# A change to a kernel

A Trainium2 kernel in raw Bass for eight cores. Each change is traced through the code before it is run; then its result is given, and at the end why.

## The inputs

From the reference program:

~~~python
kernel_name = 'mk_recurrent_d1_jaxref_r8_6a5a20'
~~~

The reference program's inputs, by name, type and shape, before any split over the cores:

~~~text
L0_attn_hidden_states: float32 [4, 1024, 256]
L0_attn_Wq: float32 [256, 2048]
L0_attn_bq: float32 [2048]
L0_attn_Wcmp: float32 [256, 1]
L0_attn_bcmp: float32 [1]
L0_attn_Wk: float32 [256, 128]
L0_attn_bk: float32 [128]
L0_attn_Wv: float32 [256, 128]
L0_attn_bv: float32 [128]
L0_attn_Wlk: float32 [256, 2048]
L0_attn_blk: float32 [2048]
L0_attn_Wlv: float32 [256, 2048]
L0_attn_blv: float32 [2048]
L0_attn_qn_w: float32 [128]
L0_attn_kn_w: float32 [128]
L0_attn_Wo: float32 [2048, 256]
L0_attn_bo: float32 [256]
L0_ffn_W1: float32 [1024, 256]
L0_ffn_W2: float32 [256, 1024]
L0_ffn_W3: float32 [1024, 256]
~~~

## The kernel

This version passes the check below. Parts that the changes do not touch are left out, as marked.

~~~python
from contextlib import ExitStack
import concourse.bass as bass
from concourse import mybir
F32, F16, BF16 = mybir.dt.float32, mybir.dt.float16, mybir.dt.bfloat16
ALU, ACT, AX = mybir.AluOpType, mybir.ActivationFunctionType, mybir.AxisListType
B, S, HID, NH, D, FF = 4, 1024, 256, 16, 128, 1024
CORES = 8
PARTS = CORES // B
P = 128
RATIO, TOPK = 4, 8
HALF = D // 4
ROT = 2 * HALF
KC = HID // P
NT = S // P
OWN = S // PARTS
QT = OWN // P
KVR = OWN + P
KT = KVR // P
KV0 = S - KVR
C = S // RATIO
CT = P // RATIO
CPAD = C - QT * CT
FC = FF // P
W = 512
TILES = NH * QT
K0, Q, K1, V0, V1 = range(5)
KSPLIT, VSPLIT = KVR // 2, 3 * P
PIECE = {K0: (1, 0, KSPLIT), Q: (0, P, OWN), K1: (1, KSPLIT, KVR - KSPLIT),
         V0: (2, 0, VSPLIT), V1: (2, VSPLIT, KVR - VSPLIT)}
# ... lines 30 to 36 stand in the diff
FWHT_SCALE = float(FF) ** -0.5
EXP = ACT.Exp
LOG_EXP = "natural_log_exp_and_others"
def layout(parts):
# ... lines 41 to 45 left out
SM, SM_COLS = layout((("wk", KC * D), ("wv", KC * D), ("bv", 2 * D), ("bo", HID), ("wcmp", HID), ("bias", NH * 4),
                      ("bk", 1), ("bk_turned", 1), ("bcmp", 1), ("qw", 1), ("kw", 1)))
CS, CS_COLS = layout((("ident", P), ("group", CT), ("had", P)))
BF, BF_COLS = layout((("ident", P), ("mask_l", 2 * 2 * P), ("mask_s", QT * C)))
TAB = KVR + C
# ... lines 51 to 57 left out
START, LAST = -1, TILES + LAG_PV + 1
# ... lines 59 to 63 left out
HW = OWN // HALVES
HT = HW // P
GROUP = ((0, 4), (4, 8), (8, 12), (12, 14), (14, 16))
def timetable():
    jobs = {m: [] for m in range(START - 1, LAST)}
# ... lines 69 to 72 left out
        jobs[m].sort(key=lambda j: (j[0] not in SUMMED, j[0] not in (V0, V1), j[1], j[0]))
    jobs[START - 1] = [(i, 0) for i in (K0, K1, Q, SK0, SK1, SQ)] + [(K0, 1), (Q, 1), (SK0, 1), (V0, 0)]
    for kind, steps in STEPS.items():
# ... lines 76 to 82 left out
BUTTERFLY_STEPS = (5, 8, 11, 14, 17, 19)
# ... lines 84 to 89 left out
def program(nc, x, xown, wqkv, wo, w1t, w3t, w2t, small, consts, spread, tables, masks, out):
    ctx = ExitStack()
    with ctx:
        def sb(name, shape, dt):
            return ctx.enter_context(nc.sbuf_tensor(name, shape, dt))
        def bank(name):
            return ctx.enter_context(nc.psum_tensor(name, [P, W], F32))
        def sem(name):
            return ctx.enter_context(nc.semaphore(name))
# ... lines 99 to 102 left out
        stg = [sb("stage0", [P, KC * FF], F32), sb("stage1", [P, KC * FF], F32)]
        xio = stg[0][:, 0:QT * HID].rearrange("p (t h) -> p t h", t=QT)
# ... lines 105 to 118 left out
        def ctx_of(u, cols):
            return by_heads[u // (NH // 2)][:, u % (NH // 2), cols]
        first, _ = layout((("x", NT * HID), ("cos", TAB), ("sin", TAB)))
# ... lines 122 to 124 left out
        xnh, xnl = sb("xnh", [P, KC, KVR], F16), sb("xnl", [P, KC, KVR], F16)
        WST = 3
        wst_ = sb("wst", [P, WST * 3 * KC * D], F32)
        wst = wst_[:, :].rearrange("p (u a k d) -> p u a k d", u=WST, a=3, k=KC)
        wch, wcl = sb("wch", [P, 2, 3, KC, D], F16), sb("wcl", [P, 2, 3, KC, D], F16)
        bvh = sb("bvh", [P, NH], F32)
# ... lines 131 to 137 stand in the diff
        sq = scratch[:, 3 * PROJ_COLS:4 * PROJ_COLS]
        rk = sb("rk", [P, 2, KSPLIT], F32)
        RB = 3
        rq, nrq = sb("rq", [P, RB, QT], F32), sb("nrq", [P, RB, QT], F32)
# ... lines 142 to 148 stand in the diff
        c_spread = scrap("spread", CT)
        c_lw = scrap("lw", CT).rearrange("p (r t) -> p r t", r=RATIO)
        c_gm, c_gs, c_gr = scrap("gm", CT), scrap("gs", CT), scrap("gr", CT)
        c_bd = scrap("bd").rearrange("p (t c) -> p t c", t=NT)
# ... lines 153 to 170 stand in the diff
        def cst(name, rows=slice(0, P)):
            a, b = CS[name]
            return cs[rows, a:b]
        ident = cst("ident")
        wk = par("wk").rearrange("p (k d) -> p k d", k=KC)
        wv = par("wv").rearrange("p (k d) -> p k d", k=KC)
        bias = par("bias")
        def head_bias(u, i, rows=slice(0, P)):
            return bias[rows, u * 4 + i:u * 4 + i + 1]
        J = [bank("proj0"), bank("proj1"), bank("proj2")]
# ... lines 181 to 186 stand in the diff
        x_in = [sem("x_in0"), sem("x_in1"), sem("x_in2")]
        w_in = [sem("w_in%d" % i) for i in range(WST)]
        w2_in, wo_in, xr_in, o_out = sem("w2_in"), sem("wo_in"), sem("xr_in"), sem("o_out")
        stage_in = [sem("stage_in%d" % i) for i in range(2)]
        set_done, cos_ready, tabk_ready, tabq_ready = (
            sem("set_done"), sem("cos_ready"), sem("tabk_ready"), sem("tabq_ready"))
        had_step, had_done = sem("had_step"), sem("had_done")
        stage_hi, stage_lo, bv_done = sem("stage_hi"), sem("stage_lo"), sem("bv_done")
        ln_stats, ln_aggr, ln_log, ln_rstd, xn_rows = (
            sem("ln_stats"), sem("ln_aggr"), sem("ln_log"), sem("ln_rstd"), sem("xn_rows"))
        xt_done, xth_done, xtl_done = sem("xt_done"), sem("xth_done"), sem("xtl_done")
        lg_done, lt_done, c_step, lw_sub, lw_exp, lw_done, wt_done, bd_done, ent_done, ent_copied = (
            sem("lg_done"), sem("lt_done"), sem("c_step"), sem("lw_sub"), sem("lw_exp"), sem("lw_done"),
            sem("wt_done"), sem("bd_done"), sem("ent_done"), sem("ent_copied"))
        ck_done, cv_done, ck_sq, ck_ss, ck_log, ck_rstd, ck_step, comp_done = (
            sem("ck_done"), sem("cv_done"), sem("ck_sq"), sem("ck_ss"), sem("ck_log"), sem("ck_rstd"),
            sem("ck_step"), sem("comp_done"))
        wqk_hi, wqk_lo, wv_hi, wv_lo = sem("wqk_hi"), sem("wqk_lo"), sem("wv_hi"), sem("wv_lo")
        proj_done, proj_used, square_done, v_done = (
            sem("proj_done"), sem("proj_used"), sem("square_done"), sem("v_done"))
        k_log, q_log, krstd_done, q_rstd, qrstd_done = (
            sem("k_log"), sem("q_log"), sem("krstd_done"), sem("q_rstd"),
            sem("qrstd_done"))
        sum_done, k_norm, lo_done = sem("sum_done"), sem("k_norm"), sem("lo_done")
        hi_done = {K0: sem("k0_hi_done"), Q: sem("q_hi_done"), K1: sem("k1_hi_done")}
# ... lines 212 to 224 stand in the diff
            return CPAD + CT * (t + 1)
        def split_tile(m):
            return divmod(m, QT)
        def low_place(u, i):
            return u * ROPED + ((K0, Q, K1) if u else (K0, K1, Q)).index(i)
        def k_place(u, i):
            return u * 2 + (K0, K1).index(i)
        ROWS = ((KV0 // P, KV0 // P + 4), (KV0 // P + 4, NT), (0, KV0 // P))
        GROUPS = ((3, 4, 5, 6), (7,), (0, 1, 2))
        STAGED = ((w1t, w1h, w1l, 0), (w3t, w3h, w3l, 1))
        SCH = KC * FF // W
        PREP = {m: n * SCH + i for n, steps in enumerate(PREP_STEPS) for i, m in enumerate(steps)}
        def staged_parts(n):
            _, h, l, buf = STAGED[n // SCH]
            cols = slice(n % SCH * W, (n % SCH + 1) * W)
            flat = "p a b -> p (a b)"
            return h[:, :, :].rearrange(flat)[:, cols], l[:, :, :].rearrange(flat)[:, cols], \
                stg[buf][:, n % SCH * W:(n % SCH + 1) * W]
        CONTEXT_AFTER = {u * QT + QT - 1: u for u in range(NH - 1)} | {(NH - 1) * QT + t: NH - 1 + t for t in range(QT)}
# ... lines 244 to 249 stand in the diff
        block = ctx.enter_context(nc.Block())
        @block.sync
        def _(sp):
            def load_rows(n):
                a, b = ROWS[n]
                sp.dma_start(xrow[:, a:b, :],
                             x[a * P:b * P, :].rearrange("(t p) h -> p t h", p=P)).then_inc(x_in[n], 16)
            def load_head(u):
                if u >= WST:
                    sp.wait_ge(wqk_lo, u - WST + 1)
                    sp.wait_ge(wv_lo, u - WST + 1)
                sp.dma_start(wst[:, u % WST, :, :, :].rearrange("p a k d -> p (a k d)"),
                             wqkv[u * P:u * P + P, :]).then_inc(w_in[u % WST], 16)
            def load_staged(n):
                src, _, _, buf = STAGED[n]
                sp.dma_start(stg[buf][:, :], src).then_inc(stage_in[n], 16)
            load_rows(0)
            sp.dma_start(cs[:, :], consts).then_inc(consts_in, 16)
            load_rows(1)
            load_rows(2)
            load_head(0)
            sp.dma_start(sml[:, :], small).then_inc(small_in, 16)
            sp.dma_start(cos_in[0:ROT, :], tables[0:ROT, :]).then_inc(tables_in, 16)
            sp.dma_start(sin_in[:, :], tables[ROT:2 * ROT, :]).then_inc(tables_in, 16)
            load_staged(0)
            load_head(1)
            sp.dma_start(c_spread, spread).then_inc(spread_in, 16)
# ... lines 277 to 291 stand in the diff
            sp.wait_ge(o_out, 16 * QT)
        @block.gpsimd
        def _(pool):
            def weights_low(u, v):
                pool.wait_ge(wv_hi if v else wqk_hi, u + 1)
                which = slice(2, 3) if v else slice(0, 2)
                flat = "p a k d -> p (a k d)"
                pool.tensor_tensor(wcl[:, u % 2, which, :, :].rearrange(flat),
                                   wst[:, u % WST, which, :, :].rearrange(flat),
                                   wch[:, u % 2, which, :, :].rearrange(flat),
                                   ALU.subtract).then_inc(wv_lo if v else wqk_lo, 1)
            def rope_sum(u, i):
                pool.wait_ge(proj_used, PIECES[i, u] + 1)
                pool.tensor_tensor(rot[0:ROT, u % 2, AT[i]], rot[0:ROT, u % 2, AT[i]], rot2[:, AT[i]],
                                   ALU.add).then_inc(sum_done, 1)
            def k_scale(u, i):
                pool.wait_ge(krstd_done, k_place(u, i) + 1)
                pool.wait_ge(sum_done, low_place(u, i) + 1)
                pool.tensor_tensor(rot[:, u % 2, AT[i]], rot[:, u % 2, AT[i]], rk[:, int(i == K1), :],
                                   ALU.mult).then_inc(k_norm, 1)
            def low(u, i):
                isk, a, n = PIECE[i]
                h, l = ((qh, ql), (kh, kl))[isk]
                cols = slice(a, a + n) if isk else slice(0, OWN)
# ... lines 316 to 327 stand in the diff
                pool.wait_ge(s_done, (len(GROUP) - 2) * QT + t + 1)
                pool.tensor_tensor(sums[:, t, :], sums[:, t, :], gate[:, t, :], ALU.mult).then_inc(z_done, 1)
                pool.wait_ge(z_done, t + 1)
                pool.tensor_tensor(xio[:, t, :], xio[:, t, :], sums[:, t, :], ALU.add).then_inc(base_done, 1)
            def staged_low(n):
                h, l, src = staged_parts(n)
                pool.wait_ge(stage_hi, n + 1)
                pool.tensor_tensor(l, src, h, ALU.subtract).then_inc(stage_lo, 1)
            def hadamard_stage(n, minus):
                src, dst = stg[n % 2], stg[1 - n % 2]
                r = (1 << n) * HID
                a = src[:, :].rearrange("p (g two r) -> p g two r", two=2, r=r)
                o = dst[:, :].rearrange("p (g two r) -> p g two r", two=2, r=r)
                if n:
                    pool.wait_ge(had_step, 2 * n)
                else:
                    pool.wait_ge(w2_in, 16)
                    pool.wait_ge(stage_lo, 2 * SCH)
                if minus:
                    pool.tensor_tensor(o[:, :, 1, :], a[:, :, 0, :], a[:, :, 1, :], ALU.subtract).then_inc(had_step, 1)
                else:
                    pool.tensor_tensor(o[:, :, 0, :], a[:, :, 0, :], a[:, :, 1, :], ALU.add).then_inc(had_step, 1)
# ... lines 350 to 359 left out
            pool.memset(eps_c[:, 0:1], LN_EPS)
            pool.memset(eps_c[:, 1:2], RMS_EPS)
            pool.memset(eps_c[:, 2:3], RMS_EPS * D).then_inc(set_done, 1)
            pool.memset(ones_f[:, :], 1.0).then_inc(set_done, 1)
# ... lines 364 to 370 stand in the diff
            pool.tensor_scalar(tabc[:, 0, :], cos_in[:, :], par("qw"), None, ALU.mult).then_inc(tabq_ready, 1)
            pool.tensor_scalar(tabs[0:ROT, :], sin_in[:, :], par("qw", slice(0, ROT)), None,
                               ALU.mult).then_inc(tabq_ready, 1)
            staged_low(0)
# ... lines 375 to 383 left out
            low(0, Q)
            weights_low(0, 1)
            rope_sum(1, K0)
            for n in range(2, SCH):
# ... lines 388 to 395 stand in the diff
                            do[task](u)
                if (n := PREP.get(m)) is not None:
                    staged_low(n)
                if m in BUTTERFLY_STEPS:
                    hadamard_stage(*divmod(BUTTERFLY_STEPS.index(m), 2))
                for kind, n in JOBS.get(m - 1, ()):
                    if kind == WOUT and n // QT == len(GROUP) - 2:
                        base(n % QT)
        @block.scalar
        def _(act):
            def weights_high(u, v):
                act.wait_ge(w_in[u % WST], 16 * (u // WST + 1))
                if u >= 2:
                    act.wait_ge(proj_done, PLACE[V1 if v else K1, u - 2] + 1)
                which = slice(2, 3) if v else slice(0, 2)
                flat = "p a k d -> p (a k d)"
                act.activation(wch[:, u % 2, which, :, :].rearrange(flat), wst[:, u % WST, which, :, :].rearrange(flat),
                               ACT.Copy).then_inc(wv_hi if v else wqk_hi, 1)
            def squares(u, i):
                act.wait_ge(proj_done, PLACE[i, u] + 1)
                isk, _, n = PIECE[i]
                act.activation(sq[:, AT[i]], bank_of(i, u)[:, 0:n], ACT.Square,
                               bias=head_bias(u, isk)).then_inc(square_done, 1)
# ... lines 419 to 426 stand in the diff
                act.wait_ge(proj_done, PLACE[kind, u] + 1)
                if n >= 2:
                    act.wait_ge(k_norm, n - 1)
                act.activation(to, bank_of(kind, u)[:, 0:KSPLIT], ACT.Ln, bias=eps_c[:, 1:2],
                               scale=1.0 / D).then_inc(k_log, 1)
                act.wait_ge(k_log, n + 1)
                act.activation(to, to, EXP, scale=-0.5).then_inc(krstd_done, 1)
            def q_factors(u):
                act.wait_ge(proj_done, PLACE[SQ, u] + 1)
                act.activation(nrq[:, u % RB, :], bank_of(SQ, u)[:, 0:QT], ACT.Ln,
                               bias=eps_c[:, 2:3]).then_inc(q_log, 1)
                act.wait_ge(q_log, u + 1)
                act.activation(rq[:, u % RB, :], nrq[:, u % RB, :], EXP, scale=-0.5).then_inc(q_rstd, 1)
            def q_negate(u):
                act.wait_ge(q_rstd, u + 1)
                act.activation(nrq[:, u % RB, :], rq[:, u % RB, :], ACT.Copy, scale=-1.0).then_inc(qrstd_done, 1)
            def exps(m):
# ... lines 444 to 459 stand in the diff
                act.activation(w2f[:, 2 * n:2 * n + 2, :].rearrange("p a b -> p (a b)"), bank_of(HAD, n)[:, :],
                               ACT.Copy).then_inc(had_done, 1)
            steps = [0]
            def logistic(to, of, scale, done):
                act.activation(to, of, EXP, scale=-scale).then_inc(logistic_step, 1)
                act.wait_ge(logistic_step, steps[0] + 1)
                act.activation(to, to, ACT.Ln, bias=ones_f[:, 0:1]).then_inc(logistic_step, 1)
                act.wait_ge(logistic_step, steps[0] + 2)
                act.activation(to, to, EXP, scale=-1.0).then_inc(done, 1)
                steps[0] += 2
            def hidden_gate(n):
# ... lines 471 to 474 left out
                logistic(f_th[:, n % 2, :], bank_of(FFU, n)[:, 0:HW], 1.0, th_done)
            def output_gate(t):
                place = PLACE[DOWN, t]
                act.wait_ge(proj_done, place + 1)
# ... lines 479 to 497 stand in the diff
                act.activation(h, src, ACT.Copy).then_inc(stage_hi, 1)
            def norm_factors(n):
                a, b = GROUPS[n][0], GROUPS[n][-1] + 1
                act.wait_ge(ln_aggr, sum(len(g) for g in GROUPS[:n + 1]))
                act.activation(lnr[:, a:b], lnm[:, a:b, 1], ACT.Ln, bias=eps_c[:, 0:1]).then_inc(ln_log, 1)
                act.wait_ge(ln_log, n + 1)
                act.activation(lnr[:, a:b], lnr[:, a:b], EXP, scale=-0.5).then_inc(ln_rstd, 1)
            def rows_high(n):
                g, k = divmod(n, KC)
                act.wait_ge(xt_done, n + 1)
                cols = slice(0, W) if g == 0 else slice(W, KVR)
                act.activation(xnh[:, k, cols], (SC, T)[g][k][:, 0:cols.stop - cols.start],
                               ACT.Copy).then_inc(xth_done, 1)
            def block_exp():
                act.wait_ge(lw_sub, 1)
                act.activation(c_lw[:, :, :], c_lw[:, :, :], EXP).then_inc(lw_exp, 1)
            def copy_entries():
                act.wait_ge(ent_done, 2)
                act.activation(c_ent[:, :, :].rearrange("p k c -> p (k c)"), T[1][:, :],
                               ACT.Copy).then_inc(ent_copied, 1)
# ... lines 518 to 538 left out
            act.activation(tabc[:, 1, :], cos_in[:, :], ACT.Copy, scale=par("kw")).then_inc(tabk_ready, 1)
            act.activation(tabs[ROT:2 * ROT, :], sin_in[:, :], ACT.Copy,
                           scale=par("kw", slice(0, ROT))).then_inc(tabk_ready, 1)
# ... lines 542 to 549 left out
            act.activation(bvh[:, :], bias[:, 2:NH * 4:4], ACT.Copy, scale=0.5).then_inc(bv_done, 1)
# ... lines 551 to 556 left out
            q_negate(0)
            squares(1, Q)
            compressed_norms()
            k_factors(1, K0)
# ... lines 561 to 568 stand in the diff
                    now = lambda task: m == step_of(task, u)
                    if now("weights qk high"):
                        weights_high(u, 0)
                    if now("factors K1"):
# ... lines 573 to 579 left out
                for kind, n in JOBS[m]:
                    if kind in (V0, V1):
                        v_rows(n, kind)
                    elif kind in (K0, Q, K1):
                        squares(n, kind)
                    elif kind not in (WOUT, *SUMMED):
                        {HAD: hadamard_rows, FFU: hidden_gate, DOWN: output_gate}[kind](n)
                if (n := CONTEXT_AFTER.get(m - LAG_PV)) is not None:
                    context(n)
                for u in range(NH):
                    if m == step_of("negated Q", u):
                        q_negate(u)
                if (n := PREP.get(m)) is not None:
                    staged_high(n)
# ... lines 594 to 601 stand in the diff
                isk, a, n = PIECE[i]
                if u == 0:
                    dve.wait_ge(tabk_ready if isk else tabq_ready, 2)
                dve.wait_ge(square_done, low_place(u, i) + 1)
# ... lines 606 to 609 left out
                bank_, pos = bank_of(i, u), slice(a, a + n)
                dve.scalar_tensor_tensor(rot[:, u % 2, AT[i]], bank_[:, 0:n], head_bias(u, isk), tabc[:, isk, pos],
                                         ALU.add, ALU.mult)
                for to, of in ((0, HALF), (HALF, 0)):
                    at = slice(isk * ROT + of, isk * ROT + of + HALF)
                    ins = dve.scalar_tensor_tensor(
                        rot2[to:to + HALF, AT[i]], bank_[of:of + HALF, 0:n], head_bias(u, 3 * isk, at),
                        tabs[at, pos], ALU.add, ALU.mult)
                ins.then_inc(proj_used, 1)
            def high(u, i):
                isk, a, n = PIECE[i]
                if isk:
                    dve.wait_ge(k_norm, k_place(u, i) + 1)
                else:
# ... lines 624 to 629 stand in the diff
                dve.wait_ge(scores_done, m + 1)
                if t == 0:
                    dve.wait_ge(qrstd_done, u + 1)
                by_itself(dve)
                dve.max(st[:, i, 0:TOPK], SC[i][:, 0:ns]).then_inc(top8_done, 1)
                dve.tensor_tensor_reduce(sloc[:, i, :], SC[i][:, C:W], mask_l[:, min(t, 1), :],
                                         1.0, -3.0e38, ALU.add, ALU.max, st[:, i, 8:9]).then_inc(locmax_done, 1)
            def mark(m):
                t, i = m % QT, m % 2
                ns = sparse_cols(t)
                dve.wait_ge(top8_done, m + 1)
                by_itself(dve)
                dve.match_replace(marked[:, i, 0:ns], st[:, i, 0:TOPK], SC[i][:, 0:ns], PICKED)
            def shift(m):
                (u, t), i = split_tile(m), m % 2
                dve.wait_ge(locmax_done, m + 1)
                dve.tensor_scalar(nm[:, i, :], st[:, i, 0:9:8], 0.1 * NEG, nrq[:, u % RB, t:t + 1], ALU.max,
                                  ALU.mult).then_inc(max_done, 1)
            def select(m):
# ... lines 649 to 655 stand in the diff
                dve.wait_ge(sum_sel, m + 1)
                dve.tensor_scalar(den[:, i, :], den[:, i, :], DEN_MIN, 2.0, ALU.max, ALU.mult).then_inc(den_done, 1)
            def factors(m):
                dve.wait_ge(den_done, m + 1)
                dve.reciprocal(rden[:, m % QT, :], den[:, m % 2, :]).then_inc(sel_done, 1)
# ... lines 661 to 668 left out
            def normalise_rows(n):
                dve.wait_ge(ln_rstd, n + 1)
                for t in GROUPS[n]:
                    dve.tensor_scalar(xrow[:, t, :], xrow[:, t, :], lnm[:, t, 0:1], lnr[:, t:t + 1], ALU.subtract,
                                      ALU.mult).then_inc(xn_rows, 1)
            def rows_low(n):
                g, k = divmod(n, KC)
                dve.wait_ge(xth_done, n + 1)
                cols = slice(0, W) if g == 0 else slice(W, KVR)
# ... lines 678 to 706 left out
            def block_diagonal():
                dve.wait_ge(wt_done, 1)
                dve.tensor_tensor(c_bd[:, :, :], X[:, WT].rearrange("p (t o) -> p t o", o=1).broadcast_to([P, NT, CT]),
                                  cst("group").rearrange("p (o c) -> p o c", o=1).broadcast_to([P, NT, CT]),
                                  ALU.mult).then_inc(bd_done, 1)
            ends = slice(KVR, TAB)
            two = "p a b -> p (a b)"
            def rotate_entries():
                dve.wait_ge(tabk_ready, 2)
                dve.wait_ge(ck_sq, 1)
                dve.scalar_tensor_tensor(c_t1[:, :], SC[0][:, 0:C], par("bk"), tabc[:, 1, ends], ALU.add,
                                         ALU.mult).then_inc(ck_step, 1)
                for to, of in ((0, HALF), (HALF, 0)):
                    at = slice(ROT + of, ROT + of + HALF)
                    ins = dve.scalar_tensor_tensor(c_t2[to:to + HALF, :], SC[0][of:of + HALF, 0:C], par("bk_turned", at),
                                                   tabs[at, ends], ALU.add, ALU.mult)
                ins.then_inc(ck_step, 1)
                dve.wait_ge(ck_step, 2)
                dve.tensor_tensor(c_t1[0:ROT, :], c_t1[0:ROT, :], c_t2[:, :], ALU.add).then_inc(ck_step, 1)
            def compressed_keys():
                dve.wait_ge(ck_rstd, 1)
                dve.wait_ge(ck_step, 3)
                dve.tensor_tensor(c_t1[:, :], c_t1[:, :], c_rk[:, :], ALU.mult).then_inc(ck_step, 1)
                dve.wait_ge(ck_step, 4)
                dve.tensor_copy(ckh[:, :], c_t1[:, :]).then_inc(ck_step, 1)
                dve.wait_ge(ck_step, 5)
# ... lines 733 to 740 stand in the diff
                if n:
                    dve.wait_ge(hid_done, n)
                dve.tensor_tensor(f_a[:, :], f_th[:, n % 2, :], bank_[:, 0:HW], ALU.mult).then_inc(gate_done, 1)
                dve.wait_ge(gate_done, n + 1)
                if n >= FC and n % FC == 0:
                    dve.wait_ge(proj_done, PLACE[DOWN, n // FC * HT - 1] + 1)
                dve.tensor_tensor(hid[:, n % FC, :], f_a[:, :], bank_[:, HW:2 * HW], ALU.mult).then_inc(hid_done, 1)
            def gating(t):
                dve.wait_ge(fth_done, t + 1)
                dve.scalar_tensor_tensor(gate[:, t, :], bank_of(DOWN, t)[:, 0:HID], FWHT_SCALE, f_g[:, :], ALU.mult,
                                         ALU.mult).then_inc(y_done, 1)
            def attention_sum(n):
# ... lines 753 to 757 left out
                dve.tensor_tensor(sums[:, t, :], bank_of(WOUT, n)[:, 0:HID], before, ALU.add).then_inc(s_done, 1)
# ... lines 759 to 784 left out
            high(0, K1)
            high(0, Q)
            rope(1, K0)
            rotate_entries()
# ... lines 789 to 794 stand in the diff
                    select(m - LAG_SEL)
                if new:
                    top8(m)
                if sel:
                    guard(m - LAG_SEL)
                if new:
                    mark(m)
                if sel:
                    factors(m - LAG_SEL)
                if new:
                    shift(m)
                for u in range(NH):
                    if u and m == step_of("high K0", u):
                        high(u, K0)
                        high(u, Q)
                for kind, n in JOBS[m]:
                    if kind in (K0, Q, K1):
# ... lines 812 to 817 stand in the diff
                    result(t - 1)
            result(QT - 1)
        @block.tensor
        def _(pe):
            def split_product(out_, lhs, rhs, start, stop):
                pairs = ((lhs[0], rhs[0]), (lhs[0], rhs[1]), (lhs[1], rhs[0]))
                for n, (l, r) in enumerate(pairs):
                    ins = pe.matmul(out_, l, r, start=start and n == 0, stop=stop and n == 2)
                return ins
            def project(u, i):
# ... lines 828 to 832 left out
                if what < 2:
                    for k in range(KC):
                        ins = split_product(bank_[:, 0:n], (wch[:, b, what, k, :], wcl[:, b, what, k, :]),
                                            (xnh[:, k, a:a + n], xnl[:, k, a:a + n]), k == 0, k == KC - 1)
                else:
                    for r in range(n // P):
                        rows = slice(a + r * P, a + r * P + P)
                        for k in range(KC):
                            ins = split_product(bank_[:, r * P:r * P + P], (xnh[:, k, rows], xnl[:, k, rows]),
# ... lines 842 to 848 left out
            def q_sums(u, kind):
                bank_ = turn_of(kind, u)
                pe.wait_ge(square_done, low_place(u, Q) + 1)
                for t in range(QT):
                    a = AT[Q].start + t * P
                    ins = pe.matmul(bank_[:, t:t + 1], sq[:, a:a + P], ones_f[:, 0:1], start=True, stop=True)
                ins.then_inc(proj_done, 1)
            def scores(m):
                (u, t), i, b = split_tile(m), m % 2, m // QT % 2
                ns = sparse_cols(t)
# ... lines 859 to 861 left out
                    pe.wait_ge(scores_used, m - 1)
                rows = slice(t * P, t * P + P)
                q = (qh[:, b, rows], ql[:, b, rows])
                split_product(SC[i][:, 0:ns], q, (ckh[:, 0:ns], ckl[:, 0:ns]), True, False)
# ... lines 866 to 895 stand in the diff
                pe.wait_ge(xn_rows, sum(len(q) for q in GROUPS[:g + 1]))
                for r, t in enumerate(GROUPS[g]):
                    ins = pe.transpose((SC, T)[g][k][:, r * P:r * P + P], xrow[:, t, k * P:k * P + P], ident)
                ins.then_inc(xt_done, 1)
            def turn_logits():
                pe.wait_ge(lg_done, NT)
                for r in range(RATIO):
                    ins = pe.matmul(X[0:CT, r * NT:r * NT + NT], cs[:, CS["ident"][0] + r:CS["ident"][1]:RATIO],
                                    c_lg[:, :], start=True, stop=True)
                ins.then_inc(lt_done, 1)
            def weights_by_row():
                pe.wait_ge(spread_in, 16)
                pe.wait_ge(lw_done, 1)
                for r in range(RATIO):
                    ins = pe.matmul(X[:, WT], c_spread[:, r * P:r * P + P], c_lw[:, r, :], start=(r == 0),
                                    stop=(r == RATIO - 1))
                ins.then_inc(wt_done, 1)
            def entries(tiles):
                pe.wait_ge(bd_done, 1)
                for t in tiles:
                    for k in range(KC):
                        a = k * C + t * CT
                        ins = pe.matmul(T[1][:, a:a + CT], xrow[:, t, k * P:k * P + P], c_bd[:, t, :], start=True,
                                        stop=True)
                ins.then_inc(ent_done, 1)
            def compressed_keys():
                pe.wait_ge(ent_copied, 1)
                for k in range(KC):
                    ins = pe.matmul(SC[0][:, 0:C], wk[:, k, :], c_ent[:, k, :], start=(k == 0), stop=(k == KC - 1))
                ins.then_inc(ck_done, 1)
            def compressed_values():
                for e in range(C // P):
                    for k in range(KC):
                        ins = pe.matmul(SC[1][:, e * D:e * D + D], c_ent[:, k, e * P:e * P + P], wv[:, k, :],
# ... lines 930 to 949 left out
            def up(n):
# ... lines 951 to 955 left out
                rows = slice(P + half * HW, P + half * HW + HW)
                for i, (wh, wl) in enumerate(((w1h, w1l), (w3h, w3l))):
                    for k in range(KC):
                        ins = split_product(bank_[:, i * HW:i * HW + HW], (wh[:, k, hcol], wl[:, k, hcol]),
                                            (xnh[:, k, rows], xnl[:, k, rows]), k == 0, k == KC - 1)
                ins.then_inc(proj_done, 1)
            def down(t):
                bank_ = turn_of(DOWN, t)
                rows = slice(t % HT * P, t % HT * P + P)
                pe.wait_ge(hid_done, (t // HT + 1) * FC)
                pe.wait_ge(had_done, KC * FF // W)
                for j in range(FC):
                    ins = pe.matmul(bank_[:, 0:HID], hid[:, j, rows], w2f[:, j, :], start=(j == 0), stop=(j == FC - 1))
                ins.then_inc(proj_done, 1)
            def attention_out(n):
# ... lines 971 to 973 left out
                rows = slice(t * P, t * P + P)
# ... lines 975 to 978 left out
                for h in range(a, b):
                    ins = pe.matmul(bank_[:, 0:HID], ctx_of(h, rows), wof[:, h, :], start=(h == a), stop=(h == b - 1))
# ... lines 981 to 1014 left out
            for m in range(START, LAST):
                if m == -1:
                    pe.wait_ge(comp_done, 1)
                    pe.wait_ge(masks_in, 16)
                    scores(0)
                if m == 0:
                    pe.wait_ge(comp_done, 2)
                for kind, n in JOBS[m]:
                    if kind in PIECE:
                        project(n, kind)
                    elif kind in SUMMED:
                        (q_sums if kind == SQ else k_sums)(n, kind)
                    else:
# ... lines 1028 to 1035 stand in the diff
    import numpy as np
    f4 = np.float32
    rows = np.roll(np.arange(S), OWN * (PARTS - 1 - part))
    inv = f4(1) / (10000.0 ** (np.arange(HALF) * (2.0 / ROT))).astype(f4)
    where = np.concatenate([rows[KV0:], rows[RATIO - 1::RATIO]]).astype(f4)
# ... lines 1041 to 1044 left out
    def put(name, v):
        a, _ = CS[name]
# ... lines 1047 to 1068 left out
    spread = np.concatenate([(p == RATIO * e.T + r).astype(f4) for r in range(RATIO)], 1)
    return out, spread, tables, masks
def kernel(**inputs):
# ... lines 1072 to 1076 left out
    rows = lambda w: np.ascontiguousarray(w.reshape(-1, P, w.shape[1]).transpose(1, 0, 2).reshape(P, -1))
# ... lines 1078 to 1094 left out
    for core in range(CORES):
        b, part = divmod(core, PARTS)
        consts, spread, tables, masks = shape_constants(part)
# ... lines 1098 to 1106 left out
~~~

## The check

Each version is built for the chip and then run in the instruction-level simulator with its race detector on. The run must end, and the outputs must be finite and agree with the reference within bounds. A version can fail by a data race, a semaphore race, a deadlock, NaN or inf, wrong values, a read of memory that it has not written, or a refusal by the build. The simulator fills memory that was never written with NaN and refuses most reads of bytes that still belong to an earlier tile. The race detector takes semaphore waits and drains, with what follows from them, as order. Queue order serves between TensorE's matmuls and transposes, except in the row-tile case below; on another engine it does not order a compute instruction's write after an earlier compute instruction's read, whatever the distance. It also counts as data races, when nothing orders them, two engines on one PSUM bank and 32-partition quadrant, reads included; two matmuls from different row tiles of one tiling mode into one bank and quadrant; and two Pool instructions in which different Q7 cores both read or both write the same 16 partitions, the cores being counted from each operand's start partition. A wait on an engine's compute instruction covers its earlier compute instructions. Most reads of SBUF or PSUM bytes last written under another tensor's name are refused, padding included.

## Change 1, to the kernel above

~~~diff
--- before.py
+++ after.py
@@ -30,7 +30,7 @@
 AT = {K0: slice(0, KSPLIT), K1: slice(KSPLIT, KVR), Q: slice(KVR, KVR + OWN)}
 ROPED = 3
 PROJ_COLS = KVR + OWN
-LAG_EXP, LAG_SEL, LAG_SCALE, LAG_TURN, LAG_PV = 1, 2, 3, 4, 5
+LAG_EXP, LAG_SEL, LAG_SPLIT, LAG_PV = 1, 2, 3, 5
 RMS_EPS, LN_EPS, DEN_MIN = 1e-6, 1e-5, 1e-9
 NEG = -1e30
 PICKED = 1e30
@@ -131,7 +131,7 @@
         qh, ql = sb("qh", [P, 2, OWN], F16), sb("ql", [P, 2, OWN], F16)
         kh, kl = sb("kh", [P, 2, KVR], F16), sb("kl", [P, 2, KVR], F16)
         VB = 3
-        vf = sb("vf", [P, VB, KT, D], F32)
+        vh, vl = sb("vh", [P, VB, KT, D], F16), sb("vl", [P, VB, KT, D], F16)
         scratch = sb("scratch", [P, 4 * PROJ_COLS], F32)
         rot = scratch[:, 0:2 * PROJ_COLS].rearrange("p (b c) -> p b c", b=2)
         rot2 = scratch[0:ROT, 2 * PROJ_COLS:3 * PROJ_COLS]
@@ -142,7 +142,7 @@
         lns, lnm, lnr = sb("lns", [P, NT, 6], F32), sb("lnm", [P, NT, 2], F32), sb("lnr", [P, NT], F32)
         early, _ = layout((("dot", 2 * HID), ("bd", NT * CT), ("ent", KC * C), ("sq", C), ("rk", C),
                            ("t1", C), ("t2", C), ("lw", RATIO * NT), ("lg", NT), ("gm", NT), ("gs", NT), ("gr", NT),
-                           ("spread", RATIO * P)))
+                           ("spread", RATIO * P), ("cv", C // P * D)))
         def scrap(name, rows=P):
             return ctx_b[0:rows, early[name][0]:early[name][1]]
         c_dot, c_lg = scrap("dot").rearrange("p (b h) -> p b h", b=2), scrap("lg")
@@ -153,18 +153,22 @@
         c_ent = scrap("ent").rearrange("p (k c) -> p k c", k=KC)
         c_sq, c_rk, c_t1, c_t2 = scrap("sq"), scrap("rk"), scrap("t1"), scrap("t2", ROT)
         ckh, ckl = sb("ckh", [P, C], F16), sb("ckl", [P, C], F16)
-        cvf = sb("cvf", [P, C // P, D], F32)
+        c_cv = scrap("cv").rearrange("p (e d) -> p e d", e=C // P)
+        cvh, cvl = sb("cvh", [P, C // P, D], F16), sb("cvl", [P, C // P, D], F16)
         sloc = sb("sloc", [P, 2, 2 * P], F32)
         marked = sb("marked", [P, 2, C], F32)
         es = sb("es", [P, 2, C], F32)
         st = sb("st", [P, 2, 10], F32)
         nm = sb("nm", [P, 2, 2], F32)
         den, rden = sb("den", [P, 2, 2], F32), sb("rden", [P, 4, 2], F32)
-        prob = sb("prob", [P, 4, W], F32)
-        pt = sb("pt", [P, 2, W], F32)
+        PB, TB = 3, 3
+        prob = sb("prob", [P, PB, W], F32)
+        halves = sb("halves", [P, QT, 2, W], F16)
+        pt = sb("pt", [P, TB, 2, W // P, P], F16)
         hid = sb("hid", [P, FC, HW], F32)
         f_th, f_a = sb("f_th", [P, 2, HW], F32), sb("f_a", [P, HW], F32)
-        f_g, f_z = sb("f_g", [P, HID], F32), sb("f_z", [P, QT, HID], F32)
+        f_g = sb("f_g", [P, HID], F32)
+        f_z = hid[:, 0:QT, :]
         def par(name, rows=slice(0, P)):
             a, b = SM[name]
             return sml[rows, a:b]
@@ -181,6 +185,7 @@
         SC = [bank("score0"), bank("score1")]
         T = [bank("turn0"), bank("turn1")]
         X = bank("context")
+        CX = [X, T[0]]
         LG, WT = slice(0, RATIO * NT), slice(RATIO * NT, RATIO * NT + NT)
         consts_in, small_in, tables_in, spread_in, masks_in = (
             sem("consts_in"), sem("small_in"), sem("tables_in"), sem("spread_in"), sem("masks_in"))
@@ -212,13 +217,15 @@
         scores_done, scores_used, top8_done, locmax_done, max_done, exp_done = (
             sem("scores_done"), sem("scores_used"), sem("top8_done"), sem("locmax_done"), sem("max_done"),
             sem("exp_done"))
-        sum_sel, den_done, sel_done, p_ready, turned, pt_ready, pv_done, ctx_done = (
-            sem("sum_sel"), sem("den_done"), sem("sel_done"), sem("p_ready"), sem("turned"), sem("pt_ready"),
+        sum_sel, den_done, sel_done, p_high, p_ready, pv_done, ctx_done = (
+            sem("sum_sel"), sem("den_done"), sem("sel_done"), sem("p_high"), sem("p_ready"),
             sem("pv_done"), sem("ctx_done"))
+        turned = [sem("turned%d" % i) for i in range(TB)]
+        v_high = sem("v_high")
         th_done, gate_done, hid_done = sem("th_done"), sem("gate_done"), sem("hid_done")
         fth_done, y_done, s_done, z_done, base_done, tile_done = (
             sem("fth_done"), sem("y_done"), sem("s_done"), sem("z_done"), sem("base_done"), sem("tile_done"))
-        psc_ready, logistic_step = sem("psc_ready"), sem("logistic_step")
+        logistic_step = sem("logistic_step")
         def bank_of(kind, n):
             return J[PLACE[kind, n] % len(J)]
         def sparse_cols(t):
@@ -244,6 +251,8 @@
         def context_part(n):
             u, t = min(n, NH - 1), n - (NH - 1)
             return (u, slice(t * P, t * P + P), u * QT + t) if t >= 0 else (u, slice(0, OWN), u * QT + QT - 1)
+        def wait_turned(eng, m):
+            eng.wait_ge(turned[m % TB], 16 * (m // TB + 1))
         paced = {nc.vector.engine: sem("dve_paced"), nc.gpsimd.engine: sem("pool_paced")}
         def by_itself(eng):
             eng.sem_inc(paced[eng.engine], 1)
@@ -277,15 +286,26 @@
             sp.dma_start(mask_words[:, :], masks).then_inc(masks_in, 16)
             load_staged(1)
             load_head(2)
-            for u in range(WST, NH):
-                load_head(u)
-                if u == WST:
-                    sp.wait_ge(stage_lo, SCH)
-                    sp.dma_start(stg[0][:, :], w2t).then_inc(w2_in, 16)
-                if u == WST + 1:
+            def turn(m):
+                sp.wait_ge(p_ready, m + 1)
+                if m >= TB:
+                    sp.wait_ge(pv_done, m - TB + 1)
+                sp.dma_start_transpose(pt[:, m % TB, :, :, :].rearrange("p h n q -> p (h n) q"),
+                                       halves[:, m % QT, :, :].rearrange("p h k -> p (h k)")
+                                       ).then_inc(turned[m % TB], 16)
+            sp.wait_ge(stage_lo, SCH)
+            sp.dma_start(stg[0][:, :], w2t).then_inc(w2_in, 16)
+            for m in range(START, LAST):
+                for u in range(WST, NH):
+                    if m == QT * (u - WST) - 1:
+                        load_head(u)
+                if m == 4:
                     sp.dma_start(wof[:, :, :].rearrange("p h d -> p (h d)"), wo).then_inc(wo_in, 16)
-            sp.wait_ge(had_step, 6)
-            sp.dma_start(xio[:, :, :], xown.rearrange("(t p) h -> p t h", p=P)).then_inc(xr_in, 16)
+                if m == BUTTERFLY_STEPS[-1] + 1:
+                    sp.wait_ge(had_step, 6)
+                    sp.dma_start(xio[:, :, :], xown.rearrange("(t p) h -> p t h", p=P)).then_inc(xr_in, 16)
+                if 0 <= m - LAG_SPLIT < TILES:
+                    turn(m - LAG_SPLIT)
             for t in range(QT):
                 sp.wait_ge(tile_done, t + 1)
                 sp.dma_start(out[t * P:t * P + P, :], xio[:, t, :]).then_inc(o_out, 16)
@@ -316,12 +336,6 @@
                 pool.wait_ge(hi_done[i], u + 1)
                 pool.tensor_tensor(l[:, u % 2, cols], rot[:, u % 2, AT[i]], h[:, u % 2, cols],
                                    ALU.subtract).then_inc(lo_done, 1)
-            def scale(m):
-                t = m % QT
-                pool.wait_ge(sel_done, m + 1)
-                by_itself(pool)
-                pool.tensor_scalar(prob[:, t, C:W], prob[:, t, C:W], rden[:, t, 1:2], 1.0,
-                                   ALU.mult, ALU.mult).then_inc(p_ready, 1)
             def base(t):
                 pool.wait_ge(y_done, QT)
                 pool.wait_ge(xr_in, 16)
@@ -364,7 +378,7 @@
             pool.wait_ge(set_done, 2)
             pool.memset(cos_in[ROT:P, :], 1.0).then_inc(cos_ready, 1)
             pool.wait_ge(cos_ready, 1)
-            pool.memset(prob[:, :, :], 0.0).then_inc(set_done, 1)
+            pool.memset(halves[:, :, :, :], 0.0).then_inc(set_done, 1)
             weights_low(0, 0)
             pool.wait_ge(tables_in, 32)
             pool.wait_ge(small_in, 16)
@@ -388,8 +402,6 @@
                 staged_low(n)
             weights_low(2, 0)
             for m in range(START, LAST):
-                if 0 <= m - LAG_SCALE < TILES:
-                    scale(m - LAG_SCALE)
                 for u in range(NH):
                     for task in TASKS:
                         if m == step_of(task, u):
@@ -419,8 +431,8 @@
             def v_rows(u, i):
                 act.wait_ge(proj_done, PLACE[i, u] + 1)
                 _, a, n = PIECE[i]
-                act.activation(vf[:, u % VB, a // P:(a + n) // P, :].rearrange("p t d -> p (t d)"),
-                               bank_of(i, u)[:, 0:n], ACT.Copy).then_inc(v_done, 1)
+                act.activation(vh[:, u % VB, a // P:(a + n) // P, :].rearrange("p t d -> p (t d)"),
+                               bank_of(i, u)[:, 0:n], ACT.Copy).then_inc(v_high, 1)
             def k_factors(u, i):
                 n, kind = k_place(u, i), SK0 if i == K0 else SK1
                 to = rk[:, int(i == K1), :]
@@ -444,16 +456,22 @@
                 (u, t), i = split_tile(m), m % 2
                 ns = sparse_cols(t)
                 act.wait_ge(max_done, m + 1)
+                if m >= PB:
+                    act.wait_ge(p_ready, m - PB + 1)
                 act.activation(es[:, i, 0:ns], SC[i][:, 0:ns], EXP, bias=nm[:, i, 0:1],
                                scale=rq[:, u % RB, t:t + 1]).then_inc(scores_used, 1)
-                act.activation(prob[:, t, C:W], sloc[:, i, :], EXP, bias=nm[:, i, 1:2],
+                act.activation(prob[:, m % PB, C:W], sloc[:, i, :], EXP, bias=nm[:, i, 1:2],
                                scale=rq[:, u % RB, t:t + 1], accum_out=den[:, i, 1:2]).then_inc(exp_done, 1)
-            def scale(m):
+            def probabilities_high(m):
                 t = m % QT
                 ns = sparse_cols(t)
                 act.wait_ge(sel_done, m + 1)
-                act.activation(prob[:, t, 0:ns], prob[:, t, 0:ns], ACT.Copy,
-                               scale=rden[:, t, 0:1]).then_inc(psc_ready, 1)
+                if m >= QT:
+                    wait_turned(act, m - QT)
+                for cols, i in ((slice(0, ns), 0), (slice(C, W), 1)):
+                    ins = act.activation(halves[:, t, 0, cols], prob[:, m % PB, cols], ACT.Copy,
+                                         scale=rden[:, t, i:i + 1])
+                ins.then_inc(p_high, 1)
             def hadamard_rows(n):
                 place = PLACE[HAD, n]
                 act.wait_ge(proj_done, place + 1)
@@ -479,19 +497,13 @@
                 if t:
                     act.wait_ge(y_done, t)
                 logistic(f_g[:, :], bank_of(DOWN, t)[:, 0:HID], FWHT_SCALE, fth_done)
-            def turned_rows(m):
-                i = m % 2
-                act.wait_ge(turned, m + 1)
-                if m >= 2:
-                    act.wait_ge(pv_done, m - 1)
-                act.activation(pt[:, i, :], T[i][:, :], ACT.Copy).then_inc(pt_ready, 1)
             def high_k1(u):
                 act.wait_ge(k_norm, k_place(u, K1) + 1)
                 act.activation(kh[:, u % 2, KSPLIT:KVR], rot[:, u % 2, AT[K1]], ACT.Copy).then_inc(hi_done[K1], 1)
             def context(n):
                 u, cols, last = context_part(n)
                 act.wait_ge(pv_done, last + 1)
-                act.activation(ctx_of(u, cols), X[:, cols], ACT.Identity, bias=bvh[:, u:u + 1]).then_inc(ctx_done, 1)
+                act.activation(ctx_of(u, cols), CX[u % 2][:, cols], ACT.Identity, bias=bvh[:, u:u + 1]).then_inc(ctx_done, 1)
             def staged_high(n):
                 h, _, src = staged_parts(n)
                 act.wait_ge(stage_in[n // SCH], 16)
@@ -561,8 +573,8 @@
             v_rows(0, V0)
             weights_high(2, 0)
             for m in range(START, LAST):
-                if 0 <= m - LAG_SCALE < TILES:
-                    scale(m - LAG_SCALE)
+                if 0 <= m - LAG_SPLIT < TILES:
+                    probabilities_high(m - LAG_SPLIT)
                 if 0 <= m - LAG_EXP < TILES:
                     exps(m - LAG_EXP)
                 for u in range(NH):
@@ -594,8 +606,6 @@
                 for u in range(1, NH):
                     if m == step_of("high K1", u):
                         high_k1(u)
-                if 0 <= m - LAG_TURN < TILES:
-                    turned_rows(m - LAG_TURN)
         @block.vector
         def _(dve):
             def rope(u, i):
@@ -624,6 +634,21 @@
                     dve.wait_ge(sum_done, low_place(u, i) + 1)
                 cols = slice(a, a + n) if isk else slice(0, OWN)
                 dve.tensor_copy((qh, kh)[isk][:, u % 2, cols], rot[:, u % 2, AT[i]]).then_inc(hi_done[i], 1)
+            def probabilities_low(m):
+                t = m % QT
+                ns = sparse_cols(t)
+                dve.wait_ge(p_high, m + 1)
+                for cols, i in ((slice(0, ns), 0), (slice(C, W), 1)):
+                    ins = dve.scalar_tensor_tensor(halves[:, t, 1, cols], prob[:, m % PB, cols], rden[:, t, i:i + 1],
+                                                   halves[:, t, 0, cols], ALU.mult, ALU.subtract)
+                ins.then_inc(p_ready, 1)
+            def v_low(u, i):
+                dve.wait_ge(v_high, u * 2 + (V0, V1).index(i) + 1)
+                _, a, n = PIECE[i]
+                tiles = slice(a // P, (a + n) // P)
+                flat = "p t d -> p (t d)"
+                dve.tensor_tensor(vl[:, u % VB, tiles, :].rearrange(flat), bank_of(i, u)[:, 0:n],
+                                  vh[:, u % VB, tiles, :].rearrange(flat), ALU.subtract).then_inc(v_done, 1)
             def top8(m):
                 (u, t), i = split_tile(m), m % 2
                 ns = sparse_cols(t)
@@ -649,7 +674,7 @@
                 t, i = m % QT, m % 2
                 ns = sparse_cols(t)
                 dve.wait_ge(exp_done, m + 1)
-                dve.scalar_tensor_tensor(prob[:, t, 0:ns], marked[:, i, 0:ns], 0.5 * PICKED, es[:, i, 0:ns],
+                dve.scalar_tensor_tensor(prob[:, m % PB, 0:ns], marked[:, i, 0:ns], 0.5 * PICKED, es[:, i, 0:ns],
                                          ALU.is_ge, ALU.mult, accum_out=den[:, i, 0:1]).then_inc(sum_sel, 1)
             def guard(m):
                 i = m % 2
@@ -733,8 +758,12 @@
                 dve.tensor_tensor(ckl[:, :], c_t1[:, :], ckh[:, :], ALU.subtract).then_inc(comp_done, 1)
             def compressed_values():
                 dve.wait_ge(cv_done, 1)
-                dve.tensor_tensor(cvf[:, :, :].rearrange(two), SC[1][:, 0:2 * D], par("bv"),
-                                  ALU.add).then_inc(comp_done, 1)
+                dve.tensor_tensor(c_cv[:, :, :].rearrange(two), SC[1][:, 0:2 * D], par("bv"),
+                                  ALU.add).then_inc(ck_step, 1)
+                dve.wait_ge(ck_step, 6)
+                dve.tensor_copy(cvh[:, :, :], c_cv[:, :, :]).then_inc(ck_step, 1)
+                dve.wait_ge(ck_step, 7)
+                dve.tensor_tensor(cvl[:, :, :], c_cv[:, :, :], cvh[:, :, :], ALU.subtract).then_inc(comp_done, 1)
             def hidden(n):
                 bank_ = bank_of(FFU, n)
                 dve.wait_ge(th_done, n + 1)
@@ -789,6 +818,7 @@
             compressed_keys()
             rope(1, Q)
             compressed_values()
+            v_low(0, V0)
             for m in range(START, LAST):
                 sel, new = 0 <= m - LAG_SEL < TILES, 0 <= m < TILES
                 if sel:
@@ -812,6 +842,10 @@
                         rope(n, kind)
                     elif kind in (FFU, DOWN, WOUT) and (kind, n) not in LAST_SHARES:
                         {FFU: hidden, DOWN: gating, WOUT: attention_sum}[kind](n)
+                    elif kind in (V0, V1):
+                        v_low(n, kind)
+                if 0 <= m - LAG_SPLIT < TILES:
+                    probabilities_low(m - LAG_SPLIT)
             for t in range(QT):
                 last_share(t)
                 if t:
@@ -866,30 +900,18 @@
                 pe.matmul(SC[i][:, 0:ns], identb[:, :], mask_s[:, t, 0:ns], start=False, stop=True)
                 keys = slice(t * P, t * P + 2 * P)
                 split_product(SC[i][:, C:W], q, (kh[:, b, keys], kl[:, b, keys]), True, True).then_inc(scores_done, 1)
-            def turn(m):
-                t, i = m % QT, m % 2
-                pe.wait_ge(p_ready, m + 1)
-                pe.wait_ge(psc_ready, m + 1)
-                if m >= 2:
-                    pe.wait_ge(pt_ready, m - 1)
-                for n in range(W // P):
-                    cols = slice(n * P, n * P + P)
-                    ins = pe.matmul(T[i][:, cols], prob[:, t, cols], ident, start=(n == 0),
-                                    stop=(n == W // P - 1), is_transpose=True)
-                ins.then_inc(turned, 1)
             def values(m):
-                (u, t), i, b = split_tile(m), m % 2, m // QT % VB
-                pe.wait_ge(pt_ready, m + 1)
+                (u, t), i, b = split_tile(m), m % TB, m // QT % VB
+                wait_turned(pe, m)
                 if t in (0, 2):
                     pe.wait_ge(v_done, u * 2 + (t == 2) + 1)
-                if u and (t == 0 or u == NH - 1):
-                    pe.wait_ge(ctx_done, u + t)
-                jobs = [(P, cvf[:, 0, :]), (sparse_cols(t) - P, cvf[:, 1, :]), (P, vf[:, b, t, :]),
-                        (P, vf[:, b, t + 1, :])]
-                for n, (rows, v) in enumerate(jobs):
-                    cols = slice(n * P, n * P + P)
-                    ins = pe.matmul(X[:, t * P:t * P + P], v[0:rows, :], pt[0:rows, i, cols], start=(n == 0),
-                                    stop=(n == len(jobs) - 1))
+                if u >= 2 and t == 0:
+                    pe.wait_ge(ctx_done, u - 1)
+                jobs = [(cvh[:, 0, :], cvl[:, 0, :]), (cvh[:, 1, :], cvl[:, 1, :]),
+                        (vh[:, b, t, :], vl[:, b, t, :]), (vh[:, b, t + 1, :], vl[:, b, t + 1, :])]
+                for n, v in enumerate(jobs):
+                    ins = split_product(CX[u % 2][:, t * P:t * P + P], v, (pt[:, i, 0, n, :], pt[:, i, 1, n, :]),
+                                        n == 0, n == len(jobs) - 1)
                 ins.then_inc(pv_done, 1)
             def turn_rows(n):
                 g, k = divmod(n, KC)
@@ -1028,8 +1050,6 @@
                         {HAD: hadamard, FFU: up, DOWN: down, WOUT: attention_out}[kind](n)
                 if 0 <= m - LAG_PV < TILES:
                     values(m - LAG_PV)
-                if 0 <= m - LAG_TURN < TILES:
-                    turn(m - LAG_TURN)
                 if 0 < m + 1 < TILES:
                     scores(m + 1)
 def shape_constants(part):
~~~

### Trace

1. Hunks in order.
- Constants: `LAG_SPLIT` = 3 replaces `LAG_SCALE` and `LAG_TURN`.
- `vf` F32 becomes `vh`/`vl` F16. `early` gains `cv` (256 columns). `cvf` becomes `c_cv`, `cvh`, `cvl`.
- `prob` has 3 slots. `halves` is [P,4,2,512] F16 and `pt` is [P,3,2,4,128] F16. `f_z` becomes a view of `hid`.
- `CX = [X, T[0]]`.
- Semaphores: `turned[3]`, `p_high`, `v_high` new; `pt_ready`, `psc_ready` gone.
- SP: the loop now issues head loads, `wo`, `xown` and the transposes.
- Pool: `scale` removed; memset moves to `halves`.
- ACT: `probabilities_high`, new `v_rows`, `context` from `CX[u % 2]`; `turned_rows` removed.
- DVE: `probabilities_low`, `v_low`, split compressed values.
- PE: `turn` removed; `values` takes split operands and new `ctx_done` waits.

2. Space. Per partition: `vh`+`vl` 7680 B, as before; `cvh`+`cvl` 1024, as before; `prob` -2048, `halves` +8192, `pt` +2048, `f_z` -4096. Net +4096 B. The total cannot be formed. `early` ends at 512+256+512+1024+32+32+512+256 = 3136 columns. Eight heads of 512 columns in one half of `by_heads` suggest 4096, though the declaration is left out.

3. Columns never written by the exponentials. `sparse_cols` gives 160, 192, 224, 256. `halves` slot is `t = m % QT`, so columns ns:256 of both halves keep the Pool memset's zeros. That memset precedes both `tabq_ready` increments on Pool; DVE waits `tabq_ready` in `rope(0, Q)` and ACT waits `sel_done`, so it is ordered before ACT's first write. All 128 rows of `cvh[:, 1, :]` can therefore multiply finite zeros.

4. `prob` ring, PB = 3. `exps(3)` writes slot 0 after `act.wait_ge(p_ready, 1)`, so `probabilities_low(0)` has read it, and that waited `p_high` 1, so ACT's own read is finished. `select(3)` waits `exp_done` 4, which carries both facts to DVE. For m=63 the wait is `p_ready` 61, i.e. tile 60, slot 0 again. `rden[:, 0]` is rewritten by `factors(4)`, after `exp_done` 5, after `p_ready` 2: `probabilities_low(0)` is covered. A cycle? `exps(M)` runs at ACT step M+1 and needs DVE's step M end, which needs ACT's step M start. No cycle.

5. `halves` and `pt`. `probabilities_high(4)` waits `turned[0]` >= 16, the DMA of tile 0; that DMA waited `p_ready` 1, so DVE's read of the high half is over too. `turn(3)` waits `pv_done` 1 before overwriting `pt` slot 0. Could two DMAs share one semaphore in flight? Tile 3 on `turned[0]` is issued only after `values(0)`, which waited for 16. At m=63, slot 0, the wait is 16*22 = 352. Each wait names a full count with nothing newer mixed in, which is what the Trainium skill's "DMA: Bandwidth & Descriptors" page asks for.

6. The transpose operand. It is 2-byte, 128 partitions, SBUF destination, issued from SP; input [128,1024] and output [128,8,128] agree, block h*4+n becoming `pt[:, i, h, n, :]`. All transposes use the SP stream, so the skill's corruption of two transpose streams does not arise. The Trainium skill does not describe the builder's exact shape checks for this call.

7. SP order. Before the loop it waits `stage_lo` 4, met by Pool's preamble `staged_low` 0 to 3. `load_head(3)` is at step -1, `load_head(4)` at 3, `load_head(15)` at 47. `load_head(5)` at step 7 waits `wv_lo` 3 ahead of `turn(4)`. PE needs that transpose at step 9; the V weight step is left out, but head 2's V is needed for tile 8, and V0 of head 0 is projected before the loop, so the wait should clear first. At step 20 `had_step` 6 needs Pool's step 19. No cycle shows.

8. V. `v_rows` increments `v_high`; `v_low` waits `u*2 + index + 1` and then increments `v_done`. ACT and DVE thus read the projection bank one after the other, and `v_done` now means both reads are over. `v_low(0, V0)` follows the ACT preamble call and needs only earlier places. In-loop order is the same `JOBS[m]` on both engines. The reuse wait in the projection code is left out.

9. Compressed values. Five `ck_step` increments precede; the add makes 6, the copy 7, each waited. `comp_done` 2 is waited by PE at m=0. `context` overwrites `ctx_b` only after `pv_done`, which follows that.

10. The wait lost with Pool's `scale`: `sel_done`. Among the remaining Pool writers, `low` waits `hi_done`, `weights_low` waits the high copy, `hadamard_stage` waits `had_step` once its `n` is above 0, `base` waits `s_done` and `z_done`. With `turned_rows` ACT loses `pv_done`; `context` still waits it. `vh[u % 3]` is written after `proj_done` for V of head u; with V0(0) placed at step -2 and one head per 4 steps, PE has by then issued `values(4u-9)`.

11. `f_z` in `hid[:, 0:4, :]`: `HW` must be 256, as two halves fill a 512 bank, matching HID. Its users are left out; if they sit in the tail after the loop, the last `down` is behind `y_done`.

12. `CX`. Head u writes `CX[u % 2]` and waits `ctx_done` u-1, i.e. context of head u-2: u=2 waits 1, u=15 waits 14. `context(u)` reads the other bank from head u+1. The last head is different: `context(15)` reads `T[0][:, 0:128]` after `pv_done` 61, while `values(61)` writes `T[0][:, 128:256]`. The old wait `u == NH - 1` gave `ctx_done` 16 here and is gone. Same bank and quadrants: does anything order them?

13. `turned` for tile 61 reaches only ACT step 64, while `context(15)` is at ACT step 65, so that path does not order them. On PE, `values(61)` is at step 66, after `JOBS[66]`. `attention_out` for the last group (14,16), tile 0, reads what `context(15)` writes, so it must wait `ctx_done` 16. Its step is left out, but `LAST` = 70 gives step 69 after the final `values(63)` at 68, just room for tile 3 one step after its context. Tiles 0..3 at 66..69 fit this, and then each job's `ctx_done` wait stands before `values(61)`, `values(62)` and `values(63)`. The lines that would settle it are omitted.

14. Numerics. Probabilities are at most about 0.5 and split into two fp16 parts, with three products kept: near fp32. Each `values` group starts once and closes before the next, so clearing the bank's bits does no harm.

15. Weighing. The rings, counts and new operands close. The riskiest access is PE's write of `T[0]` for the last head beside ACT's `context` read; it closes by `attention_out`'s need for `ctx_done` ahead of `values` if those jobs sit at 66 to 69. Otherwise it would be a PSUM bank race. The forecast is a pass, with that as the main doubt.

Verdict before the run: it passes the check (chance of passing: 66 in 100).

### Result

The version failed with a data race.

~~~text
PsumBankConflict: PSUM bank conflict (core 0): PE WRITE(turn0) and the earlier Activation READ(turn0) both use PSUM bank 5, partitions 0-31, and nothing orders them: the earlier instruction is Activation instruction #599 and engine PE is only synchronized with Activation instructions through #593.
Prior Instruction I-1997 : ACT Activation wait:S[pv_done]>=61 out=[dt.float32@ctx_b_set+3584:[[4096, 128], [1, 128]]] in=[dt.float32@turn0_set:[[512, 128], [1, 128]], dt.float32@bvh_set+15:[[16, 128], [1, 1]], 1, 0] func=ActivationFunctionType.Identity  update:S[ctx_done]++1
Current Instruction I-6776 :  PE Matmult wait:S[turned1]>=336 out=[dt.float32@turn0_set+128:[[512, 128], [1, 128]]] in=[dt.float16@pt_set+1024:[[3072, 128], [1, 128]], dt.float16@cvh_set:[[256, 128], [1, 128]]] start_tensor_calc=True stop_tensor_calc=False tile_size=(128, 128) tile_position=(0, 0) 
~~~

## Trying a fix

Step 12 found this. `turned1` >= 336 is 16*21, so the PE write at `turn0`+128 is `values(61)`; the Activation read waiting `pv_done` >= 61 is `context(15)`. The new `ctx_done` guard dropped the last head's t > 0 waits: 16, 17 and 18 must return.

~~~diff
--- before.py
+++ after.py
@@ -908,4 +908,6 @@
                 if u >= 2 and t == 0:
                     pe.wait_ge(ctx_done, u - 1)
+                if u == NH - 1 and t:
+                    pe.wait_ge(ctx_done, u + t)
                 jobs = [(cvh[:, 0, :], cvl[:, 0, :]), (cvh[:, 1, :], cvl[:, 1, :]),
                         (vh[:, b, t, :], vl[:, b, t, :]), (vh[:, b, t + 1, :], vl[:, b, t + 1, :])]
~~~

For tiles 61, 62 and 63 the waits are 16, 17 and 18, exactly the counts after `context(15)`, `context(16)` and `context(17)`. Each context needs only the previous tile's `pv_done`, and both sit one step earlier, as before the change, so no cycle arises. Tile 60 keeps 14, for head 13. No memory is added. The remaining doubt is a later fault in the tail, where `f_z` now shares `hid` and some lines are left out. Chance of passing: 88 in 100.

The patched version passed the check.

The run confirms that the three restored waits order the last head's writes behind its reads, that they bring no deadlock, and that `f_z` in `hid` raised no fault; the patched version was not run on a chip. It cures the fault. Each wait names the count of the previous tile's read and no later one. Given up is the overlap of those reads with the next tile's values; the two-bank change stays otherwise.

## Why change 1 failed

The rule that decides the case is in the check and in the Trainium skill's PSUM page: two engines on one bank and quadrant collide even at disjoint columns. The page gives status 1004 and mostly wrong data for the reads. Before the change, `if u and (t == 0 or u == NH - 1)` protected the last head's tiles. A chip has nothing else ordering this pair, so it can be harmed whenever the two overlap.

The trace in hindsight. Step 12 found the lost wait and asked the right question, and step 13 first showed that the `turned` path does not cover the read. Step 13 then went wrong: "each job's `ctx_done` wait stands before `values(61)`". It placed the four last WOUT jobs at steps 66 to 69 to fit `LAST` = 70 and rested the order on that guess, though it said itself that the deciding lines are omitted. The result refutes it for tile 61.

The steps of those jobs are not printed, so the printed code does not settle the order, but what is printed pointed to a race. A guard whose `u == NH - 1` arm was deleted, with `context_part` still splitting that head per tile, should have weighed more than a guessed timetable. Step 15 named the right access as the riskiest and then closed it with the same guess.

Step 7's "No cycle shows" rests partly on a V step it admits is omitted; the patched version, which keeps those SP lines, ran to its end.

To carry over. When a PSUM accumulator is spread over two banks and its reuse wait is relaxed, recheck the case where the bank is drained in pieces: each later write into that bank and quadrant must still be ordered against the other engine's previous read, by a wait or by what follows from one, even at disjoint columns.
